# A change to a kernel

A Trainium2 kernel in raw Bass. Each change is traced through the code before it is run; then its result is given, and at the end why.

## The inputs

The reference program's inputs, by name, type and shape:

~~~text
L0_attn_x: float32 [16, 512, 256]
L0_attn_ln1_g: float32 [256]
L0_attn_ln1_b: float32 [256]
L0_attn_ln2_g: float32 [256]
L0_attn_ln2_b: float32 [256]
L0_attn_W_qkv: float32 [256, 768]
L0_attn_W_O: float32 [256, 256]
L0_attn_b_O: float32 [256]
L0_attn_W_ug: float32 [256, 384]
L0_attn_b_ug: float32 [384]
L0_attn_B_w: float32 [256, 128]
L0_attn_A: float32 [128]
L0_attn_C_w: float32 [128, 256]
L0_attn_mlp_W1: float32 [256, 1024]
L0_attn_mlp_b1: float32 [1024]
L0_attn_mlp_W2: float32 [1024, 256]
L0_attn_mlp_b2: float32 [256]
L0_ffn_gate_w: float32 [256, 8]
L0_ffn_dense_1_w: float32 [8, 1024, 256]
L0_ffn_dense_1_b: float32 [8, 1024]
L0_ffn_dense_2_w: float32 [8, 256, 512]
L0_ffn_dense_2_b: float32 [8, 256]
L0_c: float32 [16, 256]
L0_wmod: float32 [256, 1536]
~~~

## The kernel

This version passes the check below. Parts that the changes do not touch are left out, as marked.

~~~python
import math
from contextlib import ExitStack
import concourse.bass as bass
from concourse import mybir
ALU = mybir.AluOpType
ACT = mybir.ActivationFunctionType
AX = mybir.AxisListType
F32 = mybir.dt.float32
F16 = mybir.dt.float16
BF16 = mybir.dt.bfloat16
I32 = mybir.dt.int32
U32 = mybir.dt.uint32
P = 128
D = 256
KD = D // P
L = 512
TT = L // P
# ... lines 18 to 22 left out
S = 128
FM = 4 * D
FMC = FM // P
E = 8
F = 512
FC = F // P
# ... lines 29 to 38 left out
        self.sem, self.per = sem, per
    def at(self, i, n):
        return max(i * self.per + n, 0) if isinstance(i, int) else i * self.per + n
# ... lines 42 to 48 left out
    def counter(self, name, per=1):
        return Counter(self.ctx.enter_context(self.nc.semaphore(self.phase + name)), per)
def wait_alone(eng, sem, value, passed):
    eng.wait_ge(sem, value).then_inc(passed.sem, 1)
def seed_inverse_root(dve, sig, i, n, var, v, y):
    dve.tensor_scalar(v, var, EPS, None, ALU.add).then_inc(sig.sem, 1)
# ... lines 55 to 60 left out
    for _ in range(3):
# ... lines 62 to 74 left out
    for _ in range(3):
# ... lines 76 to 82 left out
def hi_lo_products(pe, out, lhs, rhs, start, stop):
    pe.matmul(out, lhs[0], rhs[0], start=start, stop=False)
    pe.matmul(out, lhs[0], rhs[1], start=False, stop=False)
    return pe.matmul(out, lhs[1], rhs[0], start=False, stop=stop)
class Startup:
    def __init__(self, nc, ctx, din, w, scratch, out, n_rows, banks):
        self.din, self.w, self.scratch, self.out, self.n_rows, self.pm = din, w, scratch, out, n_rows, banks
        self.NB = din["cT"].shape[2]
# ... lines 91 to 134 left out
    def arrived(self, eng, j):
        eng.wait_ge(self.job_in[self.group[j]].sem, (16, 16, 32, 48, 48)[self.group[j]])
    def load_modulation(self, act):
        act.dma_start(self.cT[:], self.din["cT"]).then_inc(self.c_in.sem, 16)
        src = self.din["wmod"].rearrange("(k p) n -> p k n", p=P)
# ... lines 140 to 142 left out
    def load_job(self, sp, j):
        _, src, plus = self.jobs[j]
        sp.dma_start(self.stage[j][:], src.rearrange("(k p) n -> p k n", p=P)).then_inc(self.job_in[self.group[j]].sem, 16)
        if plus is not None:
            sp.dma_start(self.added[:], plus.rearrange("(k p) n -> p k n", p=P)).then_inc(self.job_in[self.group[j]].sem, 16)
    def load_vectors(self, sp):
        w, din = self.w, self.din
        for dst, src in ((w["g1"], din["ln1_g"]), (w["b1"], din["ln1_b"]), (w["bu"], din["b_u"]), (w["A"], din["A"]),
                         (w["g2"], din["ln2_g"]), (w["b2"], din["ln2_b"]), (w["mb1"], din["mlp_b1"])):
            sp.dma_start(dst[:], src).then_inc(self.v_in.sem, 16)
        for j, (_, b) in enumerate(self.rows):
# ... lines 154 to 161 left out
        for j, (dst, _) in enumerate(self.rows):
# ... lines 163 to 175 left out
    def high_part(self, act, j):
        dst, _, plus = self.jobs[j]
# ... lines 178 to 182 left out
    def low_part(self, eng, j, done):
        dst = self.jobs[j][0]
        eng.wait_ge(self.high.sem, j + 1)
        eng.tensor_tensor(dst[1][:], self.stage[j][:], dst[0][:], ALU.subtract).then_inc(done.sem, 1)
# ... lines 187 to 203 left out
    def raise_scale(self, dve, half, done):
        scale_ = self.mod[:, (3 * half + 1) * D:(3 * half + 2) * D]
        dve.wait_ge(self.mod_sb.sem, done)
        dve.tensor_scalar(scale_, scale_, 1.0, None, ALU.add).then_inc(self.mod_sb.sem, 1)
# ... lines 208 to 227 left out
    def add_drive(self, dve):
        src = self.stage[2]
        self.arrived(dve, 2)
        dve.tensor_tensor(src[:], src[:], self.added[:], ALU.add).then_inc(self.summed.sem, 1)
    def parity(self, dve):
        dve.wait_ge(self.grouped.sem, 1)
        dve.tensor_reduce(self.w["parity"][:], self.maskg[:], AX.X, ALU.add).then_inc(self.shaped.sem, 1)
# ... lines 235 to 239 left out
    def split_rows(self, pool):
        pool.wait_ge(self.b_in.sem, 48)
        for q in range(3):
            pool.tensor_copy(self.parts[:, :, q, :], self.brow[:]).then_inc(self.bparts.sem, 1)
            pool.wait_ge(self.bparts.sem, 2 * q + 1)
            if q < 2:
                pool.tensor_tensor(self.brow[:], self.brow[:], self.parts[:, :, q, :], ALU.subtract
                                   ).then_inc(self.bparts.sem, 1)
                pool.wait_ge(self.bparts.sem, 2 * q + 2)
# ... lines 249 to 307 left out
def mixer(nc, din, w, scratch, out, NB):
    with ExitStack() as ctx:
        m = Memory(nc, ctx, "mixer_")
        x = m.sb("x", [P, TT, D])
        shsc = m.sb("shsc", [P, 2, D])
# ... lines 313 to 315 left out
        stats = m.sb("stats", [P, TT, 6])
        mv = m.sb("mv", [P, TT, 2])
        ve = m.sb("ve", [P, TT])
        rs = m.sb("rs", [P, TT])
# ... lines 320 to 348 left out
        dve_passed, pool_passed = m.counter("dve_passed"), m.counter("pool_passed")
        s_stats = m.counter("s_stats", 8)
        s_aggr = m.counter("s_aggr", 8)
# ... lines 352 to 409 left out
        def _(sp):
# ... lines 411 to 416 left out
            def load_modulation(b):
                row = scratch["mod"][bass.ds(b, 1), 0:2 * D].rearrange("a (i d) -> a i d", i=2)
                sp.dma_start(shsc[:], row.to_broadcast([P, 2, D])).then_inc(x_in.sem, 16)
            def body(b, last):
                sp.wait_ge(k_lo.sem, k_lo.at(b, 2))
                for j in range(4):
                    r = slice(32 * j, 32 * j + 32)
                    sp.dma_start(Kz[r, j, :, :, WIN:], Kt[r, :, :, :]).then_inc(k_spread.sem, 16)
                if not last:
                    sp.wait_ge(s_norm0.sem, s_norm0.at(b, 4))
                    sp.wait_ge(s_h.sem, s_h.at(b, 2))
                    load(b + 1)
                if isinstance(b, int) and b == 0:
                    sp.wait_ge(start.mod_out.sem, 32)
                    start.store_blanks(sp)
                gate = scratch["mod"][bass.ds(b, 1), 5 * D:6 * D].to_broadcast([L, D])
                sp.dma_start(scratch["xs"][bass.ds(b * L, L), D:2 * D], gate).then_inc(gate_out.sem, 16)
                sp.wait_ge(s_h.sem, s_h.at(b, 2))
                sp.wait_ge(x1_sb.sem, x1_sb.at(b, 0))
                sp.dma_start(hres[:], h[:]).then_inc(h_kept.sem, 16)
                sp.wait_ge(x1_sb.sem, x1_sb.at(b, TT))
                sp.dma_start(scratch["x1"][bass.ds(b, 1), :, :].rearrange("a (t p) d -> p (a t) d", p=P),
                             x1[:]).then_inc(x1_out.sem, 16)
# ... lines 440 to 454 left out
        def _(pe):
# ... lines 456 to 528 left out
            def gate_and_attention(b, t):
# ... lines 530 to 540 left out
                hi_lo_products(pe, sc[:, t, D:], [sth[:, tok], stl[:, tok]], [a[:, 0, :] for a in w["nc"]],
                               False, False)
                pe.matmul(sc[:, t, D:], w["ones3"][:], w["bo3"][:], start=False, stop=True).then_inc(gate_mm.sem, 1)
            def recurrence_out(b, t):
                tok = slice(t * P, (t + 1) * P)
# ... lines 546 to 551 left out
                hi_lo_products(pe, y_bank[t % 2], [sth[:, tok], stl[:, tok]],
# ... lines 553 to 598 left out
        def _(act):
# ... lines 600 to 651 left out
        def moments(dve, b, src, half):
            for t in range(TT):
                dve.bn_stats(stats[:, t, :], src[:, t, :]).then_inc(s_stats.sem, 1)
        def aggregate(dve, b, half):
            wait_alone(dve, s_stats.sem, s_stats.at(b, 4 * half + 4), dve_passed)
            for t in range(TT):
                dve.bn_aggr(mv[:, t, :], stats[:, t, :]).then_inc(s_aggr.sem, 1)
            dve.wait_ge(s_aggr.sem, s_aggr.at(b, 4 * half + 4))
            seed_inverse_root(dve, s_seed, b, SEED * half, mv[:, :, 1], ve[:], rs[:])
        def normalize(dve, b, src, half, done):
            dve.wait_ge(s_rstd.sem, s_rstd.at(b, NEWTON * (half + 1)))
            for t in range(TT):
                dve.tensor_scalar(nrm[:, t, :], src[:, t, :], mv[:, t, 0:1], rs[:, t:t + 1], ALU.subtract,
# ... lines 665 to 682 left out
        def _(dve):
            def split_x(b):
# ... lines 685 to 688 left out
                for k in range(KD):
                    dve.wait_ge(xT_hi.sem, xT_hi.at(b, k + 1))
                    dve.tensor_tensor(xTl[:, k, WIN:], xTf[:, k, :], xTh[:, k, WIN:], ALU.subtract
                                      ).then_inc(xT_lo.sem, 1)
            def body(b, last):
                for c in range(2):
                    dve.wait_ge(q_hi.sem, q_hi.at(b, 2 * c + 2))
                    for par in range(2):
                        dve.scalar_tensor_tensor(out=Ql[:, c, :, par, :], in0=by_window(q_bank[c]),
                                                 scalar=w["parity"][:, par:par + 1], in1=Qh[:, c, :, par, :],
                                                 op0=ALU.mult, op1=ALU.subtract).then_inc(q_lo.sem, 1)
                for c in range(2):
                    dve.wait_ge(k_hi.sem, k_hi.at(b, c + 1))
                    dve.tensor_tensor(Kt[:, 1, c, :], k_bank[c], Kt[:, 0, c, :], ALU.subtract
                                      ).then_inc(k_lo.sem, 1)
                for s in steps:
# ... lines 705 to 710 left out
                    if s == 1:
                        dve.wait_ge(drive_sb.sem, drive_sb.at(b, 1))
                        dve.wait_ge(st_lo.sem, st_lo.at(b, 0))
                        dve.tensor_tensor_scan(st[:], w["A"][:, 0:1].to_broadcast([P, L]), drv[:], 0.0, ALU.mult,
                                               ALU.add).then_inc(scanned.sem, 1)
# ... lines 716 to 719 left out
                    if 0 <= s - 2 < NW:
# ... lines 721 to 724 left out
                        for par in range(2):
                            r = slice(WIN * par, WIN * par + WIN)
                            dve.tensor_tensor(on[r, n % 2, :, :], pvO[r, :, DH * par:DH * par + DH],
                                              rden[r, n % 2, :].unsqueeze(2).to_broadcast([WIN, PAIRS, DH]),
# ... lines 729 to 733 left out
                    if 0 <= s - 3 < NW:
                        n = s - 3
                        dve.wait_ge(oT_hi.sem, oT_hi.at(b, n + 1))
                        dve.tensor_tensor(oTl[:, :, WIN * n:WIN * n + WIN],
                                          pj[:, n % 2, 0:P].rearrange("p (a q) -> p a q", a=2),
                                          oTh[:, :, WIN * n:WIN * n + WIN], ALU.subtract).then_inc(oT_lo.sem, 1)
                for t in range(TT):
                    dve.wait_ge(gate_sb.sem, gate_sb.at(b, t + 1))
                    dve.scalar_tensor_tensor(out=mix[:, t, :], in0=mix[:, t, :], scalar=1.0, in1=sc[:, t, D:],
                                             op0=ALU.add, op1=ALU.mult).then_inc(gated.sem, 1)
                    dve.wait_ge(gated.sem, gated.at(b, t + 1))
                    dve.wait_ge(y_mm.sem, y_mm.at(b, t + 1))
                    dve.scalar_tensor_tensor(out=mix[:, t, :], in0=mix[:, t, :], scalar=0.5,
                                             in1=y_bank[t % 2], op0=ALU.mult, op1=ALU.add
# ... lines 748 to 750 left out
            def refine(half):
                n = 10 * half
                for step in [lambda: dve.tensor_scalar(ve[:], ve[:], -0.5, None, ALU.mult)] + 3 * [
                        lambda: dve.tensor_tensor(nt[:], rs[:], rs[:], ALU.mult),
                        lambda: dve.tensor_tensor(nt[:], nt[:], ve[:], ALU.mult),
                        lambda: dve.scalar_tensor_tensor(out=rs[:], in0=nt[:], scalar=1.5, in1=rs[:], op0=ALU.add,
# ... lines 757 to 760 left out
            def normalize_first(src, done):
                for t in range(TT):
                    dve.tensor_scalar(nrm[:, t, :], src[:, t, :], mv[:, t, 0:1], rs[:, t:t + 1], ALU.subtract,
# ... lines 764 to 777 left out
            for n, (i, op) in enumerate(((1, ALU.mult), (0, ALU.add))):
                src = nrm if i == 1 else h
                for t in range(TT):
                    dve.tensor_tensor(h[:, t, :], src[:, t, :], shsc[:, i, :], op).then_inc(h_first.sem, 1)
# ... lines 782 to 796 left out
        def _(pool):
            def inverse_deviation(b, half):
                pool.wait_ge(s_seed.sem, s_seed.at(b, SEED * (half + 1)))
                refine_inverse_root(pool, s_rstd, b, NEWTON * half, ve[:], rs[:], nt[:], pool_passed)
            def modulate(b):
                inverse_deviation(b, 0)
                pool.wait_ge(s_norm0.sem, s_norm0.at(b, 4))
                pool.wait_ge(h_kept.sem, h_kept.at(b, 0))
                pool.tensor_tensor(h[:], nrm[:], shsc[:, 1:2, :].to_broadcast([P, TT, D]), ALU.mult
                                   ).then_inc(s_h.sem, 1)
                pool.wait_ge(s_h.sem, s_h.at(b, 1))
                pool.tensor_tensor(h[:], h[:], shsc[:, 0:1, :].to_broadcast([P, TT, D]), ALU.add
                                   ).then_inc(s_h.sem, 1)
                inverse_deviation(b, 1)
            def body(b, last):
                pool.wait_ge(st_hi.sem, st_hi.at(b, 1))
                pool.tensor_tensor(stl[:], st[:], sth[:], ALU.subtract).then_inc(st_lo.sem, 1)
                if not last:
                    modulate(b + 1)
                pool.wait_ge(h_kept.sem, h_kept.at(b, 16))
                pool.wait_ge(x1_out.sem, x1_out.at(b, 0))
                for t in range(TT):
                    pool.wait_ge(mixed.sem, mixed.at(b, t + 1))
                    pool.tensor_tensor(x1[:, t, :], mix[:, t, :], hres[:, t, :], ALU.add).then_inc(x1_sb.sem, 1)
            start.constants(pool)
            start.split_rows(pool)
# ... lines 823 to 827 left out
            pool.sem_inc(s_h.sem, 2)
            pool.sem_inc(s_rstd.sem, 2 * NEWTON)
            loop(pool, body)
# ... lines 831 to 837 stand in the diff
        m = Memory(nc, ctx, "mlp_")
        xa = m.sb("xa", [P, TT, D])
        xb = m.sb("xb", [P, TT, D])
        x = m.sb("x", [P, TT, D])
        ga = m.sb("ga", [P, 1, D])
        shsc = m.sb("shsc", [P, 2, D])
        nrm = m.sb("nrm", [P, TT, D])
        stats = m.sb("stats", [P, 2, TT, 6])
        mv = m.sb("mv", [P, 2, TT, 2])
        ve, rs, nt = (m.sb(n, [P, 2, TT]) for n in ("ve", "rs", "nt"))
# ... lines 848 to 850 left out
        hd = [m.sb(n, [P, FMC, L], F16) for n in ("hidh", "hidl")]
        stage = m.sb("stage", [P, PIECE])
        piece = expert_pieces(din, x_w, stage)
        x2 = m.sb("x2", [P, TT, D])
        h2 = m.sb("h2", [P, TT, D])
# ... lines 856 to 872 left out
        po = m.ps("po", [P, 2, 512])
# ... lines 874 to 877 left out
        xa_in = m.counter("xa_in", 16)
        xb_in = m.counter("xb_in", 48)
        sh_in = m.counter("sh_in", 16)
        dve_passed, pool_passed = m.counter("dve_passed"), m.counter("pool_passed")
        s_stats, s_aggr = m.counter("s_stats", 4), m.counter("s_aggr", 4)
        root = m.counter("root", ROOT)
        s_norm = m.counter("s_norm", 4)
        t_stats, t_aggr = m.counter("t_stats", 4), m.counter("t_aggr", 4)
        t_norm = m.counter("t_norm", 4)
# ... lines 887 to 889 left out
        hid_hi, hid_lo = m.counter("hid_hi", FMC), m.counter("hid_lo", FMC - len(POOLED))
        hid_lo_pool = m.counter("hid_lo_pool", len(POOLED))
        out_mm = m.counter("out_mm", TT)
        out_sb = m.counter("out_sb", TT)
        x2_sb = m.counter("x2_sb", TT)
# ... lines 895 to 901 stand in the diff
        gapped = m.counter("gapped", 1)
        hT_mm, hT_sb = m.counter("hT_mm", 2), m.counter("hT_sb", 2)
        gate_mm = m.counter("gate_mm", 1)
        prefix_mm = m.counter("prefix_mm", 1)
        route = m.counter("route", ROUTE)
        sent = m.counter("sent", 16 * 2 * TT)
# ... lines 908 to 924 stand in the diff
            return ap[bass.ds(b * L, L), lo:hi].rearrange("(t p) d -> p t d", p=P)
        @block.sync
# ... lines 927 to 933 stand in the diff
                sp.wait_ge(piece_lo.sem, piece_lo.at(b, 0))
                for src, area, _ in piece(b):
                    sp.dma_start(area, src).then_inc(piece_in.sem, 16)
                sp.wait_ge(x2_sb.sem, x2_sb.at(b, 0))
                sp.dma_start(xb[:], rows_of(scratch["x1"], b)).then_inc(xb_in.sem, 16)
                sp.dma_start(x[:], rows_of(din["x"], b)).then_inc(xb_in.sem, 16)
                sp.dma_start(ga[:], scratch["mod"][bass.ds(b, 1), 2 * D:3 * D].rearrange("a (i d) -> a i d", i=1)
                             .to_broadcast([P, 1, D])).then_inc(xb_in.sem, 16)
                sp.wait_ge(s_h2.sem, s_h2.at(b, 0))
                sp.dma_start(shsc[:], scratch["mod"][bass.ds(b, 1), 3 * D:5 * D]
                             .rearrange("a (i d) -> a i d", i=2).to_broadcast([P, 2, D])).then_inc(sh_in.sem, 16)
# ... lines 945 to 947 left out
        def _(pe):
            def transpose_x(b):
                for k in range(KD):
                    if k == 0:
                        pe.wait_ge(s_norm.sem, s_norm.at(b, 4))
# ... lines 953 to 957 left out
            def hidden(b, c):
# ... lines 959 to 962 left out
                for k in range(KD):
                    last = hi_lo_products(pe, pj[:, c % 2, :], [a[:, k, c * P:(c + 1) * P] for a in w["w1"]],
# ... lines 965 to 980 stand in the diff
                for u in range(2):
                    for t in (2 * u, 2 * u + 1):
                        for i in range(2):
                            for k in range(KD):
                                at = ((t % 2) * 4 + i * 2 + k) * P
                                last = pe.transpose(pt[:, u, at:at + P], rows[:, t, i, k * P:(k + 1) * P],
                                                    w["identh"][:])
                    last.then_inc(hT_mm.sem, 1)
            def gate(a):
                pe.wait_ge(hT_sb.sem, hT_sb.at(a, 2))
                for t in range(TT):
                    for k in range(KD):
                        last = hi_lo_products(pe, pg[:, t * E:(t + 1) * E], [hT[:, t, i * 2 + k, :] for i in range(2)],
                                              [g[:, k, :] for g in w["gate"]], k == 0, k == KD - 1)
                last.then_inc(gate_mm.sem, 1)
            def prefix(a):
                pe.wait_ge(route.sem, route.at(a, 12))
                flat = mem[:].rearrange("p t e -> p (t e)")
                pe.matmul(pp[:, 0:TT * E], w["before"][:], flat, start=True, stop=False)
                for t in range(1, TT):
                    pe.matmul(pp[:, t * E:TT * E], w["ones"][:], flat[:, 0:(TT - t) * E], start=False,
                              stop=(t == TT - 1))
                for t in range(TT):
# ... lines 1004 to 1027 stand in the diff
            def copy_rows(a):
                for u in range(2):
                    act.wait_ge(hT_mm.sem, hT_mm.at(a, u + 1))
                    act.copy(hT[:, 2 * u:2 * u + 2, :, :].rearrange("p t i q -> p (t i q)"), pt[:, u, :]
                             ).then_inc(hT_sb.sem, 1)
# ... lines 1033 to 1040 left out
            def weigh(a):
                act.wait_ge(route.sem, route.at(a, 13))
                act.activation(gap[:], gap[:], ACT.Tanh, scale=0.5).then_inc(gapped.sem, 1)
            def store_rows(a):
                act.wait_ge(row_lo.sem, row_lo.at(a, 1))
                act.dma_start(token_rows(scratch["xs"], a, 0, D), rows[:].bitcast(F32).rearrange(
                    "p t i d -> p t (i d)")).then_inc(row_out.sem, 16)
# ... lines 1048 to 1058 stand in the diff
                        low_done(act, b, c - HB)
                        act.activation(hid[:, c % HB, :], pj[:, c % 2, :], ACT.Gelu, bias=w["mb1"][:, c:c + 1]
                                       ).then_inc(hid_f.sem, 1)
# ... lines 1062 to 1118 stand in the diff
                dve.wait_ge(row_hi.sem, row_hi.at(a, 1))
                dve.tensor_tensor(rows[:, :, 1, :], h2[:], rows[:, :, 0, :], ALU.subtract).then_inc(row_lo.sem, 1)
            def choose(a):
                n = 0
                def step(ins, wait=True):
                    nonlocal n
                    ins.then_inc(route.sem, 1)
                    n += 1
                    if wait:
                        wait_alone(dve, route.sem, route.at(a, n), dve_passed)
                dve.wait_ge(gate_mm.sem, gate_mm.at(a, 1))
                step(dve.tensor_copy(lg[:].rearrange("p t e -> p (t e)"), pg[:, 0:TT * E]))
                for t in range(TT):
                    step(dve.max(srt[:, t, :], lg[:, t, :]), t == TT - 1)
                for t in range(TT):
                    step(dve.max_index(ix[:, t, :], srt[:, t, :], lg[:, t, :]), t == TT - 1)
                step(dve.tensor_copy(ixf[:].rearrange("p (t k) -> p t k", k=2), ix[:, :, 0:2]))
                step(dve.tensor_tensor(oh[:], iota8[:].unsqueeze(1).to_broadcast([P, 2 * TT, E]),
                                       ixf[:].unsqueeze(2).to_broadcast([P, 2 * TT, E]), ALU.is_equal))
                both = oh[:].rearrange("p (t k) e -> p t k e", k=2)
                step(dve.tensor_tensor(mem[:], both[:, :, 0, :], both[:, :, 1, :], ALU.add))
                step(dve.tensor_tensor(gap[:], srt[:, :, 0], srt[:, :, 1], ALU.subtract), False)
                return n
            def place(a):
# ... lines 1143 to 1145 left out
                dve.tensor_copy(entry[:, :, :, 0].bitcast(I32), ids[:].unsqueeze(2).to_broadcast([P, TT, 2])
# ... lines 1147 to 1149 left out
                for ins in (
                    lambda: dve.tensor_tensor(pos[:], pp[:, 0:TT * E].rearrange("p (t e) -> p t e", e=E),
                                              base[:].unsqueeze(1).to_broadcast([P, TT, E]), ALU.add),
                    lambda: dve.tensor_tensor(base[:], base[:], pp[:, TT * E:TT * E + E], ALU.add),
                    lambda: dve.tensor_tensor(picked[:].rearrange("p (t k) e -> p t k e", k=2), both,
                                              pos[:].unsqueeze(2).to_broadcast([P, TT, 2, E]), ALU.mult),
                    lambda: dve.tensor_reduce(slotf[:], picked[:], AX.X, ALU.add),
                    lambda: dve.tensor_copy(slot[:], slotf[:]),
                ):
                    ins().then_inc(route.sem, 1)
                    n += 1
                    dve.wait_ge(route.sem, route.at(a, n))
                dve.wait_ge(gapped.sem, gapped.at(a, 1))
                for k, sign in ((0, 0.5), (1, -0.5)):
                    dve.tensor_scalar(entry[:, :, k, 1], gap[:], sign, 0.5, ALU.mult, ALU.add).then_inc(route.sem, 1)
                dve.wait_ge(counted.sem, counted.at(a, 1))
                dve.tensor_scalar(ids[:], ids[:], float(L), None, ALU.add).then_inc(counted.sem, 1)
                dve.wait_ge(route.sem, route.at(a, 20))
            def low_x(b):
                for k in range(KD):
                    dve.wait_ge(xT_hi.sem, xT_hi.at(b, k + 1))
                    dve.tensor_tensor(xT[1][:, k, :], xTf[:, k, :], xT[0][:, k, :], ALU.subtract
                                      ).then_inc(xT_lo.sem, 1)
            def add_x1(b, t):
# ... lines 1174 to 1228 stand in the diff
                for t in range(TT):
                    for k in range(2):
                        pool.indirect_dma_start(
                            out=scratch["queue"], out_offset=bass.IndirectOffsetOnAxis(
                                ap=slot[:, 2 * t + k:2 * t + k + 1], axis=0),
                            in_=entry[:, t, k, :], in_offset=None
# ... lines 1235 to 1254 stand in the diff
            pool.iota(ids[:], pattern=[[P, TT]], base=0, channel_multiplier=1,
                      allow_small_or_imprecise_dtypes=True).then_inc(ready.sem, 1)
# ... lines 1257 to 1265 stand in the diff
        m = Memory(nc, ctx, "plan_")
        row = lambda name, n, dt=F32: m.sb(name, [1, n], dt)
        cnt, whole, cum, ones = (m.sb(n, [P, E]) for n in ("cnt", "whole", "cum", "ones"))
        cnti = m.sb("cnti", [P, E], I32)
        tile, ex, before, first = (row(n, n_tiles) for n in ("tile", "ex", "before", "first"))
# ... lines 1271 to 1277 left out
        def _(pool):
# ... lines 1279 to 1284 left out
        def _(dve):
            per_tile = lambda ap: ap[:].unsqueeze(2).to_broadcast([1, n_tiles, E])
            per_expert = lambda ap: ap[0:1, :].unsqueeze(1).to_broadcast([1, n_tiles, E])
            base = keep["base"]
            dve.wait_ge(made.sem, 3)
            for n, ins in enumerate((
                lambda: dve.tensor_tensor(cnt[:], base[:], start[:], ALU.subtract),
                lambda: dve.tensor_scalar(cnti[:], cnt[:], float(ROWS - 1), None, ALU.add),
                lambda: dve.tensor_scalar(cnti[:], cnti[:], ROWS.bit_length() - 1, None, ALU.logical_shift_right),
                lambda: dve.tensor_copy(whole[:], cnti[:]),
                lambda: dve.tensor_tensor_scan(cum[:], ones[:], whole[:], 0.0, ALU.mult, ALU.add),
                lambda: dve.tensor_scalar(tile[:], tile[:], cum[0:1, E - 1:E], None, ALU.min),
                lambda: dve.tensor_tensor(ge[:], per_tile(tile), per_expert(cum), ALU.is_ge),
                lambda: dve.tensor_reduce(ex[:], ge[:], AX.X, ALU.add),
                lambda: dve.tensor_tensor(gn[:], ge[:], per_expert(whole), ALU.mult),
                lambda: dve.tensor_reduce(before[:], gn[:], AX.X, ALU.add),
                lambda: dve.tensor_tensor(first[:], tile[:], before[:], ALU.subtract),
                lambda: dve.tensor_scalar(first[:], first[:], float(ROWS), None, ALU.mult),
                lambda: dve.scalar_tensor_tensor(out=first[:], in0=ex[:], scalar=float(capacity), in1=first[:],
                                                 op0=ALU.mult, op1=ALU.add),
# ... lines 1305 to 1310 left out
def expert_pieces(din, x, stage):
    half = FC // 2
    w1 = din["x_w1"].rearrange("e (k p) n -> (e k) p n", p=P)
    w2 = din["x_w2"].rearrange("e (h f p) d -> (e h) p f d", p=P, f=half)
    stage1, stage2 = stage[:, 0:2 * F], stage[:, 2 * F:].rearrange("p (f d) -> p f d", f=half)
# ... lines 1316 to 1321 left out
def expert_weights(nc, din, x, first):
    with ExitStack() as inner:
# ... lines 1324 to 1331 left out
        def _(sp):
            sp.dma_start(x["b1"][:], din["x_b1"]).then_inc(bias_in.sem, 16)
            sp.dma_start(x["b2"][:], din["x_b2"].rearrange("(a e) d -> a e d", a=1).to_broadcast([P, E, D])
                         ).then_inc(bias_in.sem, 16)
            for n, (src, area, _) in enumerate(jobs):
                sp.wait_ge(split.sem, max(n - 1, 0))
                sp.dma_start(area, src).then_inc(loaded.sem, 16)
# ... lines 1339 to 1341 left out
        def _(act):
            for n, (_, area, places) in enumerate(jobs):
# ... lines 1344 to 1346 left out
        def _(dve):
            dve.wait_ge(bias_in.sem, 32)
            dve.tensor_scalar(x["b1"][:, :, FC:], x["b1"][:, :, FC:], 1.0, None, ALU.add).then_inc(bias_up.sem, 1)
            for n, (_, area, places) in enumerate(jobs):
                dve.wait_ge(split_hi.sem, n + 1)
                dve.tensor_tensor(places[1], area, places[0], ALU.subtract).then_inc(split.sem, 1)
def experts(nc, w, x, keep, scratch, out, capacity, n_tiles):
# ... lines 1354 to 1359 left out
    with ExitStack() as ctx:
# ... lines 1361 to 1373 left out
        py = m.ps("py", [P, 2, 512])
# ... lines 1375 to 1387 left out
        def loop(eng, body):
            for s in range(SLOTS):
                body(s, 0, s)
            with eng.Fori(1, groups - 1) as i:
# ... lines 1392 to 1399 left out
        def expert_of(eng, tile):
            return eng.value_load(keep["tiles"][0:1, 0, bass.ds(tile, 1)], min_val=0, max_val=E - 1)
        def row_of(eng, tile):
            return eng.value_load(keep["tiles"][0:1, 1, bass.ds(tile, 1)], min_val=0, max_val=last_row)
# ... lines 1404 to 1406 left out
        def _(sp):
# ... lines 1408 to 1412 left out
            def body(tile, i, s):
                if left(tile, LEAD + 1):
                    load(tile + LEAD + 1, *slot_after(i, s, LEAD + 1))
# ... lines 1416 to 1419 left out
        def _(pe):
# ... lines 1421 to 1429 left out
            def up(tile, u, e):
                pe.wait_ge(xT_sb.sem, xT_sb.at(tile, 1))
                for q in range(2):
                    pe.wait_ge(g_sb.sem, g_sb.at(tile - 1, 2 * q + 2))
                    pe.wait_ge(v_sb.sem, v_sb.at(tile - 1, 2 * q + 2))
                    for part, bank in ((0, pg), (1, pv)):
                        for f in range(2):
                            col = part * F + (2 * q + f) * P
                            for k in range(KD):
                                last = hi_lo_products(
# ... lines 1440 to 1444 left out
            def down(tile, u, e):
                pe.wait_ge(h_lo.sem, h_lo.at(tile, 2))
                pe.wait_ge(y_sb.sem, y_sb.at(tile - 1, 0))
                for t in range(RT):
                    for f in range(FC):
                        last = hi_lo_products(
# ... lines 1451 to 1454 left out
            def body(tile, i, s):
                first = isinstance(tile, int) and tile == 0
                e_up = expert_of(pe, tile)
                e_down = None if first else expert_of(pe, tile - 1)
                up(tile, s % 2, e_up)
                if not first:
                    down(tile - 1, 1 - s % 2, e_down)
                if left(tile, 2):
                    turn(tile + 2, *slot_after(i, s, 2))
# ... lines 1464 to 1468 left out
        def _(act):
            def copy_rows(tile, u):
                act.wait_ge(turned.sem, turned.at(tile, 1))
                act.copy(xT[:, u, :, :, :].rearrange("p i k r -> p (i k) r"), pt[:]).then_inc(xT_sb.sem, 1)
            def body(tile, i, s):
                u = s % 2
                e = expert_of(act, tile)
                def gates_and_values(q):
                    act.wait_ge(h_f.sem, h_f.at(tile - 1, q + 1))
                    act.wait_ge(up_mm.sem, up_mm.at(tile, q + 1))
                    for dst, bank, bias, fn, done in ((g, pg, 0, ACT.Gelu_apprx_sigmoid, g_sb),
                                                      (v, pv, FC, ACT.Identity, v_sb)):
                        for f in range(2):
                            act.activation(dst[:, q, f * ROWS:(f + 1) * ROWS], bank[:, q, f * ROWS:(f + 1) * ROWS], fn,
                                           bias=x["b1"][:, bass.ds(e, 1), bias + 2 * q + f]).then_inc(done.sem, 1)
                def high(q):
                    act.wait_ge(down_mm.sem, down_mm.at(tile - 1, 0))
                    act.wait_ge(h_f.sem, h_f.at(tile, q + 1))
                    act.copy(flat(h[0], u, q), hf[:, q, :]).then_inc(h_hi.sem, 1)
                gates_and_values(0)
                gates_and_values(1)
                high(0)
                high(1)
                if left(tile, 2):
                    copy_rows(tile + 2, u)
            copy_rows(0, 0)
            copy_rows(1, 1)
            loop(act, body)
        @block.vector
        def _(dve):
            def body(tile, i, s):
# ... lines 1500 to 1509 left out
                def low(q):
                    dve.wait_ge(h_hi.sem, h_hi.at(tile, q + 1))
                    dve.tensor_tensor(flat(h[1], u, q), hf[:, q, :], flat(h[0], u, q), ALU.subtract
# ... lines 1513 to 1521 left out
            def finish(tile, i, s):
# ... lines 1523 to 1527 left out
                dve.tensor_tensor(y[:, u, :, :], py[:, u, :].rearrange("p (t d) -> p t d", t=RT),
                                  x["b2"][:, bass.ds(e, 1), :].to_broadcast([P, RT, D]), ALU.add
# ... lines 1530 to 1538 left out
        def _(pool):
# ... lines 1540 to 1548 left out
            def scatter(tile, i, s):
# ... lines 1550 to 1552 left out
                for t in range(RT):
                    pool.indirect_dma_start(
                        out=out, out_offset=bass.IndirectOffsetOnAxis(
                            ap=entry[:, s, t, 0:1].bitcast(I32), axis=0),
                        in_=y[:, s % 2, t, :], in_offset=None, compute_op=ALU.add).then_inc(added[s].sem, 16)
            def body(tile, i, s):
                if left(tile, LEAD):
                    gather(tile + LEAD, *slot_after(i, s, LEAD))
                if not (isinstance(tile, int) and tile == 0):
                    scatter(tile - 1, *slot_after(i, s, -1))
# ... lines 1563 to 1629 left out
    NB = a["x"].shape[0]
# ... lines 1631 to 1647 left out
def build(nc, arrays):
    NB = arrays["x"].shape[0]
    capacity = NB * L + ROWS
    din = {n: nc.dram_tensor(f"in_{n}", v.shape, mybir.dt.from_np(v.dtype), kind="ExternalInput").ap()
# ... lines 1652 to 1656 left out
    for name, shape, dt in (("mod", (NB, 6 * D), F32), ("x1", (NB, L, D), F32),
                            ("xs", (NB * L + ROWS, 2 * D), F32), ("queue", (queue_rows, 2), F32)):
        scratch[name] = nc.dram_tensor(f"scratch_{name}", shape, dt).ap()
# ... lines 1660 to 1665 left out
    NB = arrays["x"].shape[0]
# ... lines 1667 to 1669 left out
~~~

## The check

Each version is built for the chip and then run in the instruction-level simulator with its race detector on. The run must end, and the outputs must be finite and agree with the reference within bounds. A version can fail by a data race, a semaphore race, a deadlock, NaN or inf, wrong values, a read of memory that it has not written, or a refusal by the build. The simulator fills memory that was never written with NaN and refuses most reads of bytes that still belong to an earlier tile.

## Change 1, to the kernel above

~~~diff
--- before.py
+++ after.py
@@ -831,7 +831,7 @@
 ROUTE = 20
 GATE_TOP = 9.0 / (1.0 + math.exp(-1.702 * 9.0))
 HB = 4
-POOLED = (0, 1, 2)
+POOLED = (0, 1, 2, 3)
 def mlp(nc, din, w, x_w, scratch, out, NB, keep, capacity):
     assert NB <= 2 * E
     with ExitStack() as ctx:
@@ -895,7 +895,7 @@
         piece_in, piece_hi, piece_lo = m.counter("piece_in", 32), m.counter("piece_hi", 2), m.counter("piece_lo", 2)
         x2_gated = m.counter("x2_gated", TT)
         x2_out = m.counter("x2_out", 16)
-        s_h2 = m.counter("s_h2", 2)
+        s_h2 = m.counter("s_h2", TT)
         row_hi, row_lo = m.counter("row_hi", 1), m.counter("row_lo", 1)
         row_out = m.counter("row_out", 16)
         counted = m.counter("counted", 2)
@@ -908,17 +908,19 @@
         ready = m.counter("ready", 1)
         block = ctx.enter_context(nc.Block())
         def loop(eng, body):
-            body(0, False, False, False)
-            body(1, True, False, False)
-            with eng.Fori(2, NB - 1) as b:
-                body(b, True, True, False)
-            body(NB - 1, True, True, True)
+            for b in range(3):
+                body(b, b, False)
+            with eng.Fori(3, NB - 1) as b:
+                body(b, 3, False)
+            body(NB - 1, 3, True)
         def low_done(eng, b, c):
             if c < 0:
                 b, c = b - 1, c + FMC
             on_pool = len([q for q in POOLED if q <= c])
             sig, n = (hid_lo_pool, on_pool) if c in POOLED else (hid_lo, c + 1 - on_pool)
             eng.wait_ge(sig.sem, sig.at(b, n))
+        def half(ap, t):
+            return ap[:, t % 2, t // 2 * D:(t // 2 + 1) * D]
         def rows_of(ap, b):
             return ap[bass.ds(b, 1), :, :].rearrange("a (t p) d -> p (a t) d", p=P)
         def token_rows(ap, b, lo, hi):
@@ -927,7 +929,7 @@
         def _(sp):
             def load_x1(b):
                 sp.dma_start(xa[:], rows_of(scratch["x1"], b)).then_inc(xa_in.sem, 16)
-            def body(b, second, third, last):
+            def body(b, behind, last):
                 if not last:
                     sp.wait_ge(s_norm.sem, s_norm.at(b + 1, 0))
                     load_x1(b + 1)
@@ -965,16 +967,13 @@
                                           [a[:, k, :] for a in xT], k == 0, k == KD - 1)
                 last.then_inc(hid_mm.sem, 1)
             def project(b, t):
-                if t >= 2:
-                    pe.wait_ge(out_sb.sem, out_sb.at(b, t - 1))
-                else:
-                    pe.wait_ge(out_sb.sem, out_sb.at(b, 0))
+                pe.wait_ge(out_sb.sem, out_sb.at(b - 1, t + 1))
                 for c in range(FMC):
                     if t == 0:
                         low_done(pe, b, c)
-                    hi_lo_products(pe, po[:, t % 2, 0:D], [a[:, c, t * P:(t + 1) * P] for a in hd],
+                    hi_lo_products(pe, half(po, t), [a[:, c, t * P:(t + 1) * P] for a in hd],
                                    [a[:, c, :] for a in w["w2"]], c == 0, False)
-                pe.matmul(po[:, t % 2, 0:D], w["ones3"][:], w["b23"][:], start=False, stop=True
+                pe.matmul(half(po, t), w["ones3"][:], w["b23"][:], start=False, stop=True
                           ).then_inc(out_mm.sem, 1)
             def transpose_rows(a):
                 pe.wait_ge(row_lo.sem, row_lo.at(a, 1))
@@ -1004,24 +1003,26 @@
                     last = pe.matmul(pp[:, TT * E:TT * E + E], w["ones"][:], mem[:, t, :], start=(t == 0),
                                      stop=(t == TT - 1))
                 last.then_inc(prefix_mm.sem, 1)
-            def body(b, second, third, last):
+            def body(b, behind, last):
                 for c in range(FMC):
                     hidden(b, c)
-                    if third and c == 1:
-                        transpose_rows(b - 2)
-                if third:
-                    gate(b - 2)
+                    if behind >= 3 and c == 0:
+                        prefix(b - 3)
                 if not last:
                     transpose_x(b + 1)
+                if behind >= 2:
+                    transpose_rows(b - 2)
                 for t in range(TT):
                     project(b, t)
-                    if third and t == 0:
-                        prefix(b - 2)
+                    if behind >= 2 and t == 1:
+                        gate(b - 2)
             transpose_x(0)
             loop(pe, body)
+            prefix(NB - 3)
             for a in (NB - 2, NB - 1):
                 transpose_rows(a)
                 gate(a)
+            for a in (NB - 2, NB - 1):
                 prefix(a)
         @block.scalar
         def _(act):
@@ -1048,11 +1049,13 @@
             def store_x2(b):
                 act.wait_ge(x2_sb.sem, x2_sb.at(b + 1, 0))
                 act.dma_start(token_rows(out, b, 0, D), x2[:]).then_inc(x2_out.sem, 16)
-            def body(b, second, third, last):
+            def body(b, behind, last):
+                if behind >= 3:
+                    weigh(b - 3)
                 for c in range(FMC + 1):
-                    if third and c == 1:
+                    if behind >= 2 and c == 1:
                         store_rows(b - 2)
-                    if second and c == 2:
+                    if behind >= 1 and c == 2:
                         store_x2(b - 1)
                     if c < FMC:
                         act.wait_ge(hid_mm.sem, hid_mm.at(b, c + 1))
@@ -1062,57 +1065,69 @@
                     if c > 0:
                         act.wait_ge(hid_f.sem, hid_f.at(b, c))
                         act.copy(hd[0][:, c - 1, :], hid[:, (c - 1) % HB, :]).then_inc(hid_hi.sem, 1)
-                    if third and c == 2:
-                        copy_rows(b - 2)
-                if third:
-                    weigh(b - 2)
                 if not last:
                     x_parts(b + 1)
+                if behind >= 2:
+                    copy_rows(b - 2)
                 act.wait_ge(piece_in.sem, piece_in.at(b, 32))
                 for _, area, places in piece(b):
                     act.copy(places[0], area).then_inc(piece_hi.sem, 1)
             x_parts(0)
             loop(act, body)
+            weigh(NB - 3)
+            store_rows(NB - 2)
+            copy_rows(NB - 2)
             store_x2(NB - 1)
-            for a in (NB - 2, NB - 1):
-                store_rows(a)
-                copy_rows(a)
-                weigh(a)
+            store_rows(NB - 1)
+            copy_rows(NB - 1)
+            weigh(NB - 2)
+            weigh(NB - 1)
             act.wait_ge(x2_out.sem, 16 * NB)
             act.wait_ge(row_out.sem, 16 * NB)
         @block.vector
         def _(dve):
+            def moments_x1(b):
+                dve.wait_ge(xa_in.sem, xa_in.at(b, 16))
+                for t in range(TT):
+                    dve.bn_stats(stats[:, 0, t, :], xa[:, t, :]).then_inc(s_stats.sem, 1)
+            def moments_x2(a):
+                for t in range(TT):
+                    dve.wait_ge(x2_sb.sem, x2_sb.at(a, t + 1))
+                    dve.bn_stats(stats[:, 1, t, :], x2[:, t, :]).then_inc(t_stats.sem, 1)
             def deviations(passed, of_x1, of_x2):
-                sets = [(0, of_x1, xa, s_stats, s_aggr, s_norm), (1, of_x2, x2, t_stats, t_aggr, t_norm)]
-                sets = [one for one in sets if one[1] is not None]
-                for i, b, src, sig_st, _, _ in sets:
-                    if i == 0:
-                        dve.wait_ge(xa_in.sem, xa_in.at(b, 16))
-                    else:
-                        dve.wait_ge(x2_sb.sem, x2_sb.at(b, TT))
+                if of_x1 is not None:
+                    dve.wait_ge(s_norm.sem, s_norm.at(of_x1, 0))
+                    wait_alone(dve, s_stats.sem, s_stats.at(of_x1, 4), dve_passed)
                     for t in range(TT):
-                        dve.bn_stats(stats[:, i, t, :], src[:, t, :]).then_inc(sig_st.sem, 1)
-                for i, b, _, sig_st, sig_ag, sig_norm in sets:
-                    dve.wait_ge(sig_norm.sem, sig_norm.at(b, 0))
-                    wait_alone(dve, sig_st.sem, sig_st.at(b, 4), dve_passed)
+                        dve.bn_aggr(mv[:, 0, t, :], stats[:, 0, t, :]).then_inc(s_aggr.sem, 1)
+                if of_x2 is not None:
+                    dve.wait_ge(s_h2.sem, s_h2.at(of_x2, 0))
+                    wait_alone(dve, t_stats.sem, t_stats.at(of_x2, 4), dve_passed)
                     for t in range(TT):
-                        dve.bn_aggr(mv[:, i, t, :], stats[:, i, t, :]).then_inc(sig_ag.sem, 1)
-                for _, b, _, _, sig_ag, _ in sets:
-                    dve.wait_ge(sig_ag.sem, sig_ag.at(b, 4))
-                k = slice(sets[0][0], sets[-1][0] + 1)
+                        dve.bn_aggr(mv[:, 1, t, :], stats[:, 1, t, :]).then_inc(t_aggr.sem, 1)
+                    dve.wait_ge(t_aggr.sem, t_aggr.at(of_x2, 4))
+                if of_x1 is not None:
+                    dve.wait_ge(s_aggr.sem, s_aggr.at(of_x1, 4))
+                k = slice(0 if of_x1 is not None else 1, 2 if of_x2 is not None else 1)
                 inverse_root(dve, root, passed, mv[:, k, :, 1], ve[:, k, :], rs[:, k, :], nt[:, k, :])
             def norm_x1(b):
                 dve.wait_ge(xT_mm.sem, xT_mm.at(b, 0))
                 for t in range(TT):
                     dve.tensor_scalar(nrm[:, t, :], xa[:, t, :], mv[:, 0, t, 0:1], rs[:, 0, t:t + 1], ALU.subtract,
                                       ALU.mult).then_inc(s_norm.sem, 1)
-            def norm_x2(a):
+            def scale_x2(a):
+                dve.wait_ge(sh_in.sem, sh_in.at(a, 16))
                 dve.wait_ge(row_lo.sem, row_lo.at(a, 0))
                 for t in range(TT):
-                    dve.tensor_scalar(h2[:, t, :], x2[:, t, :], mv[:, 1, t, 0:1], rs[:, 1, t:t + 1], ALU.subtract,
-                                      ALU.mult).then_inc(t_norm.sem, 1)
+                    dve.scalar_tensor_tensor(out=h2[:, t, :], in0=x2[:, t, :], scalar=mv[:, 1, t, 0:1],
+                                             in1=shsc[:, 1, :], op0=ALU.subtract, op1=ALU.mult).then_inc(t_norm.sem, 1)
+            def shift_x2(a):
+                for t in range(TT):
+                    dve.wait_ge(t_norm.sem, t_norm.at(a, t + 1))
+                    dve.scalar_tensor_tensor(out=h2[:, t, :], in0=h2[:, t, :], scalar=rs[:, 1, t:t + 1],
+                                             in1=shsc[:, 0, :], op0=ALU.mult, op1=ALU.add).then_inc(s_h2.sem, 1)
             def split_rows(a):
-                dve.wait_ge(s_h2.sem, s_h2.at(a, 2))
+                dve.wait_ge(s_h2.sem, s_h2.at(a, TT))
                 dve.wait_ge(row_out.sem, row_out.at(a, 0))
                 dve.wait_ge(hT_mm.sem, hT_mm.at(a, 0))
                 dve.tensor_copy(rows[:, :, 0, :], h2[:]).then_inc(row_hi.sem, 1)
@@ -1174,55 +1189,57 @@
                 if t == 0:
                     dve.wait_ge(xb_in.sem, xb_in.at(b, 48))
                 dve.wait_ge(out_mm.sem, out_mm.at(b, t + 1))
-                dve.tensor_tensor(xb[:, t, :], po[:, t % 2, 0:D], xb[:, t, :], ALU.add).then_inc(out_sb.sem, 1)
-            def body(b, second, third, last):
-                if second or not last:
-                    deviations(b + 1, None if last else b + 1, b - 1 if second else None)
-                if second:
-                    norm_x2(b - 1)
+                dve.tensor_tensor(xb[:, t, :], half(po, t), xb[:, t, :], ALU.add).then_inc(out_sb.sem, 1)
+            def body(b, behind, last):
+                if not last:
+                    moments_x1(b + 1)
+                if behind >= 3:
+                    place(b - 3)
+                if behind >= 1:
+                    moments_x2(b - 1)
+                if behind >= 1 or not last:
+                    deviations(b + 1, None if last else b + 1, b - 1 if behind >= 1 else None)
+                if not last:
+                    norm_x1(b + 1)
                 for c in range(FMC):
                     if c not in POOLED:
                         dve.wait_ge(hid_hi.sem, hid_hi.at(b, c + 1))
                         dve.tensor_tensor(hd[1][:, c, :], hid[:, c % HB, :], hd[0][:, c, :], ALU.subtract
                                           ).then_inc(hid_lo.sem, 1)
-                    if c == 4 and not last:
-                        norm_x1(b + 1)
-                if third:
-                    choose(b - 2)
-                add_x1(b, 0)
-                if third:
-                    place(b - 2)
+                if behind >= 1:
+                    scale_x2(b - 1)
                 if not last:
                     low_x(b + 1)
+                add_x1(b, 0)
+                if behind >= 1:
+                    shift_x2(b - 1)
                 add_x1(b, 1)
+                if behind >= 1:
+                    split_rows(b - 1)
+                add_x1(b, 2)
+                if behind >= 2:
+                    choose(b - 2)
+                add_x1(b, 3)
                 for n, (_, area, places) in enumerate(piece(b)):
                     dve.wait_ge(piece_hi.sem, piece_hi.at(b, n + 1))
                     dve.tensor_tensor(places[1], area, places[0], ALU.subtract).then_inc(piece_lo.sem, 1)
-                add_x1(b, 2)
-                add_x1(b, 3)
-                if second:
-                    split_rows(b - 1)
             dve.wait_ge(ready.sem, 3)
+            moments_x1(0)
             deviations(0, 0, None)
             norm_x1(0)
             low_x(0)
             loop(dve, body)
-            choose(NB - 2)
-            place(NB - 2)
+            place(NB - 3)
+            moments_x2(NB - 1)
             deviations(NB + 1, None, NB - 1)
-            norm_x2(NB - 1)
+            scale_x2(NB - 1)
+            shift_x2(NB - 1)
             split_rows(NB - 1)
-            choose(NB - 1)
-            place(NB - 1)
+            for a in (NB - 2, NB - 1):
+                choose(a)
+                place(a)
         @block.gpsimd
         def _(pool):
-            def modulate(a):
-                pool.wait_ge(t_norm.sem, t_norm.at(a, 4))
-                pool.wait_ge(sh_in.sem, sh_in.at(a, 16))
-                for n, (i, op) in enumerate(((1, ALU.mult), (0, ALU.add))):
-                    pool.tensor_tensor(h2[:], h2[:], shsc[:, i:i + 1, :].to_broadcast([P, TT, D]), op
-                                       ).then_inc(s_h2.sem, 1)
-                    pool.wait_ge(s_h2.sem, s_h2.at(a, n + 1))
             def send(a):
                 wait_alone(pool, counted.sem, counted.at(a, 1), pool_passed)
                 wait_alone(pool, route.sem, route.at(a, 20), pool_passed)
@@ -1235,20 +1252,19 @@
                         ).then_inc(sent.sem, 16)
             def residual(b):
                 pool.wait_ge(x2_out.sem, x2_out.at(b, 0))
+                pool.wait_ge(t_norm.sem, t_norm.at(b, 0))
                 for t in range(TT):
                     pool.wait_ge(out_sb.sem, out_sb.at(b, t + 1))
                     pool.tensor_tensor(xb[:, t, :], xb[:, t, :], ga[:, 0, :], ALU.mult).then_inc(x2_gated.sem, 1)
                     pool.wait_ge(x2_gated.sem, x2_gated.at(b, t + 1))
                     pool.tensor_tensor(x2[:, t, :], xb[:, t, :], x[:, t, :], ALU.add).then_inc(x2_sb.sem, 1)
-            def body(b, second, third, last):
+            def body(b, behind, last):
                 for c in POOLED:
                     pool.wait_ge(hid_hi.sem, hid_hi.at(b, c + 1))
                     pool.tensor_tensor(hd[1][:, c, :], hid[:, c % HB, :], hd[0][:, c, :], ALU.subtract
                                        ).then_inc(hid_lo_pool.sem, 1)
-                if second:
-                    modulate(b - 1)
-                if third:
-                    send(b - 2)
+                if behind >= 3:
+                    send(b - 3)
                 residual(b)
             pool.iota(iota8[:], pattern=[[1, E]], base=0, channel_multiplier=0,
                       allow_small_or_imprecise_dtypes=True).then_inc(ready.sem, 1)
@@ -1257,9 +1273,8 @@
             pool.iota(base[:], pattern=[[capacity, E]], base=0, channel_multiplier=0,
                       allow_small_or_imprecise_dtypes=True).then_inc(ready.sem, 1)
             loop(pool, body)
-            send(NB - 2)
-            modulate(NB - 1)
-            send(NB - 1)
+            for a in (NB - 3, NB - 2, NB - 1):
+                send(a)
             pool.wait_ge(sent.sem, 16 * 2 * TT * NB)
 def plan(nc, keep, capacity, n_tiles):
     with ExitStack() as ctx:
~~~

### Trace

1. Hunks in order.
 - `POOLED` becomes four chunks. This resizes `hid_lo` (FMC - 4 = 4) and `hid_lo_pool` (4).
 - `s_h2` goes from 2 to TT per block.
 - `loop` peels b = 0, 1, 2, then Fori 3 to NB-2, then NB-1, passing `behind`. A new `half(ap, t)` places t in bank t % 2, column half t // 2, of `po`.
 - PE: `project` has a new wait and new columns. `prefix` moves to b-3; `transpose_rows` and `gate` are reordered; the tail changes.
 - ACT: `weigh` moves to b-3, `copy_rows` moves later, and the tail changes.
 - DVE: the moments are split out, `scale_x2`/`shift_x2` replace `norm_x2` and Pool's `modulate`, and `place` moves to b-3.
 - Pool: `modulate` is removed, `send` moves to b-3, and `residual` gains a `t_norm` wait.

2. `low_done` with four pooled chunks. For c = 4 the count is hid_lo, 4+1-4 = 1; for c = 7 it is 4, equal to the period. For c = 3 it is hid_lo_pool 4. At b = 0, c-HB = -4 maps to (b = -1, c = 4): at(-1, 1) = max(-4+1, 0) = 0. Pool increments 4 times a block and DVE 4 times. The counts agree.

3. `hd[0]` chunk 0 of block b against `project(b-1, 3)` still reading it. ACT's copy follows the Gelu, which waited `hid_mm.at(b, 1)`. On PE `hidden(b, 0)` comes after all of `project(b-1)`, and the Trainium skill's TensorE page has matmuls complete in program order. That covers it.

4. The DVE replacement for `modulate`. `scale_x2(a)` reads `x2`, `mv[:, 1]` and `shsc[:, 1]`, waiting `sh_in.at(a, 16)` and `row_lo.at(a, 0)`; the latter means the previous `h2` has been split. `shift_x2` waits `t_norm.at(a, t + 1)`, so each t's read of `h2` follows its write. The algebra (x-m)*s*r + shift equals the earlier result. `split_rows` waits `s_h2.at(a, TT)` = 4a+4, matching four increments. SP reloads `shsc` behind `s_h2.at(b, 0)`, after shift(b-1).
 `mv[:, 1]` and `rs[:, 1]` are rewritten only after `s_h2.at(of_x2, 0)`, and `mv[:, 0]` only after `s_norm.at(of_x1, 0)`. `residual(b)` overwrites `x2` behind `t_norm.at(b, 0)`, hence after scale(b-1), and the statistics were awaited before that. These reads are all ordered.

5. Could the new order deadlock? Take b = 3. DVE `place(0)` needs `prefix_mm` of 0: PE issues `prefix(0)` after `hidden(3, 0)`, and `route` 12 of block 0 came from `choose(0)` in DVE body 2. `gapped` of 0 comes from `weigh(0)` at the start of ACT body 3, behind `route` 13. `choose(1)` needs `gate(1)`, which PE issues after `project(3, 1)`; its `hT_sb` comes from `copy_rows(1)` after `x_parts(4)`, and its `row_lo` from `split_rows(1)` in DVE body 2. `project(3, 0)` needs DVE lows that precede `choose(1)`. `moments_x2(2)` needs `residual(2)`, fed by body 2's `add_x1`. No cycle shows among the printed waits.

6. `route` numbering: `choose` makes 1+4+4+1+1+1+1 = 13 steps and `place` 5+2 = 7, so 20. DVE runs place(b-3), then choose(b-2), in every body, and the tail runs place(NB-3), choose(NB-2), place(NB-2), choose(NB-1), place(NB-1). The values stay monotone.

7. `po` halves. `project(b, 2)` writes `po[:, 0, 256:512]`, bank 0, and waits only `out_sb.at(b - 1, 3)`. The old `out_sb.at(b, t - 1)` wait is gone. DVE's `add_x1(b, 0)` reads `po[:, 0, 0:256]` once `out_mm.at(b, 1)` is met. Is there any order between the two? PE goes on through `project(b, 1)` and, for behind >= 2, `gate(b - 2)`, which waits only `hT_sb`. DVE may be in `scale_x2` or `low_x` first, then read bank 0 while PE fills its other half. The bytes are disjoint, the bank and quadrants are the same, and nothing orders them. The Trainium skill's PSUM page says that a TensorE write and a VectorE read in one bank and quadrant collide even at disjoint columns. Start flags do no harm: t = 0's group is complete when t = 2's start clears the bits, and data is kept. This is an unordered bank conflict, present already at b = 0.

8. `pt` and `hT` across blocks. In a body `transpose_rows(b-2)` comes after the preceding block's `gate`, which waited `hT_sb` 2, so `pt` had been copied out. `copy_rows(a)` follows `hT_mm(a)`, which follows `gate(a-1)` on PE. The tail alternates transpose and gate, so it holds too.

9. `pg` across blocks. `gate(a)` writes `pg[:, t * E:(t + 1) * E]` with no index on a, and its only wait is `hT_sb.at(a, 2)`. DVE's `choose(a)` reads `pg[:, 0:TT * E]` into `lg`. What kept gate(a+1) from overwriting it was `prefix(a)` between them on PE, with its `route.at(a, 12)`. In the loop this remains: body b issues prefix(b-3) before gate(b-2).

10. The PE tail: `prefix(NB - 3)`, transpose_rows(NB-2), gate(NB-2), transpose_rows(NB-1), gate(NB-1), and only then prefix(NB-2). So gate(NB-1) no longer waits for any `route` value of NB-2. Could another chain supply the order? gate(NB-1) needs `hT_sb` of NB-1 from `copy_rows(NB - 1)`, which needs `hT_mm`, then `row_lo.at(NB-1, 1)` from `split_rows(NB - 1)`. In the DVE tail `split_rows(NB - 1)` stands before `for a in (NB - 2, NB - 1): choose(a)`, so the chain leaves DVE before choose(NB-2) reads `pg`. ACT between has store_rows(NB-2), copy_rows(NB-2), store_x2(NB-1), store_rows(NB-1), copy_rows(NB-1); `weigh(NB - 2)` and `weigh(NB - 1)`, which wait on `route`, come later. Nothing orders the read of `pg` for NB-2 against the write for NB-1. They are the same bytes, on PE and DVE.

11. Would values go wrong first? DVE issues the copy right after the split, while gate(NB-1) must pass eight transposes and the ACT copies per half, so the read probably wins in time and values may stay right. A detector that goes by ordering reports it regardless.

12. Remaining: `send(b - 3)` waits `route` 20 of that block, set early in DVE body b. `entry`'s reuse guard is in left-out lines and is not judged. The new `scalar_tensor_tensor` operands are all SBUF, with [P, 1] scalars, legal on VectorE.

13. Weighing: counts, algebra and progress hold. Two unordered pairs remain: the `po` bank shared by project(b, 2) and add_x1(b, 0), met from the first block, and the overwrite of `pg` by gate(NB-1) against choose(NB-2) in the tail, an overlap of exact bytes. The forecast is a data race, with the bank conflict met first and the `pg` overlap standing even if only bytes are compared.

Verdict before the run: it fails with a data race (chance of passing: 5 in 100).

### Result

The version failed with a data race.

~~~text
PsumBankConflict: PSUM bank conflict (core 0): PE WRITE(mlp_po) and the earlier DVE READ(mlp_po) both use PSUM bank 2, partitions 0-31, and nothing orders them: the earlier instruction is DVE instruction #1808 and engine PE is only synchronized with DVE instructions through #1805.
Prior Instruction I-5560 : DVE TensorTensor wait:S[mlp_out_mm]>=1 out=[dt.float32@mlp_xb_set:[[1024, 128], [1, 256]]] in=[dt.float32@mlp_po_set:[[1024, 128], [1, 256]], dt.float32@mlp_xb_set:[[1024, 128], [1, 256]]] op=AluOpType.add  update:S[mlp_out_sb]++1
Current Instruction I-3976 :  PE Matmult wait:S[mlp_out_sb]>=0 out=[dt.float32@mlp_po_set+256:[[1024, 128], [1, 256]]] in=[dt.float16@w_w2_hi_set:[[2048, 128], [1, 256]], dt.float16@mlp_hidh_set+256:[[4096, 128], [1, 128]]] start_tensor_calc=True stop_tensor_calc=False tile_size=(128, 128) tile_position=(0, 0) 
~~~

## Trying a fix

Step 7 found it: PE's write at `mlp_po_set+256` waits only `mlp_out_sb>=0`; DVE #1808, `add_x1(b, 0)`, increments that semaphore afterwards. Waits must cover each bank's last read. Step 10's `pg` race is mended by the tail's order; a wait also covers `pp`, likely its bank neighbour.

~~~diff
--- before.py
+++ after.py
@@ -968,5 +968,5 @@
                 last.then_inc(hid_mm.sem, 1)
             def project(b, t):
-                pe.wait_ge(out_sb.sem, out_sb.at(b - 1, t + 1))
+                pe.wait_ge(out_sb.sem, out_sb.at(b, t - 1 if t >= 2 else 0))
                 for c in range(FMC):
                     if t == 0:
@@ -1022,6 +1022,6 @@
             for a in (NB - 2, NB - 1):
                 transpose_rows(a)
+                pe.wait_ge(route.sem, route.at(a - 1, 15))
                 gate(a)
-            for a in (NB - 2, NB - 1):
                 prefix(a)
         @block.scalar
~~~

Each `project` now follows the previous read of its bank, across blocks too. In the tail, `route` 15 of block a - 1 follows the reads of `pg` and `pp`; `prefix(NB - 2)` precedes that wait, and those reads need no `gapped`, so no cycle shows. Later `route` increments follow DVE's own wait for 15. The remaining risk is a fault in left-out lines or a bank shared in an unprinted way. Chance of passing: 82 in 100.

The patched version passed the check.

The check passes; the version was not run on a chip. The patch orders both `po` banks and `pg`, with more order than needed. For t = 0 and 1, `out_sb` 4b adds nothing, since the first `low_done` already follows `residual(b - 1)`. It gives up starting t = 2 and 3 early, which the shared banks require, and the tail's late `prefix(NB - 2)`. The tail's wait for 15 guesses at left-out lines (`pp`'s bank, `place`'s first count); no run tested the tail alone.

## Why change 1 failed

The PSUM page of the Trainium skill supplies the rule: a TensorE write and a VectorE read must not use one bank and quadrant together, even at disjoint columns. In the first kernel `out_sb.at(b, t - 1)` for t >= 2 gave that order. Returning `half` to `0:D` alone would leave the race and overlap the bytes.

A chip is harmed when the two coincide: by that page, a collision error and wrong data read.

The trace in hindsight. The forecast was right. Step 7 decided it, naming the very pair; its "bank 0" is `po`'s own first bank. Two steps are false. Step 13 counts two unordered pairs, but `project(b, 3)` and `add_x1(b, 1)` are a third, in `po`'s second bank, and the same repaired wait orders it. The other is step 6's "in every body". `place(b - 3)` needs behind >= 3 and `choose(b - 2)` behind >= 2, so bodies 0 and 1 run neither and body 2 only `choose`; the total 20 stands. Step 11 guesses at timing. Step 12 leaves `entry` to unseen lines. No run reported the `pg` fault of steps 9 and 10, so it rests on the code. The patched version lacks it: `prefix(NB - 2)` again precedes `gate(NB - 1)`, and its `route` 12 comes after `choose(NB - 2)` has copied `pg`. That version's pass, with added waits, also speaks against a deadlock in step 5.

To carry over. When a change packs two PSUM outputs into different columns of one bank and drops the wait between them, check that each other engine's read of the bank is still ordered against the TensorE writes to the same quadrants of it, since disjoint columns do not separate engines.
